# A change to a kernel

A Trainium2 kernel in raw Bass. Each change is traced through the code before it is run; then its result is given, and at the end why.

## The inputs

From the reference program:

~~~python
kernel_name = 'mk_seq_postln_d1_jaxref_r4_7e9052'
~~~

The reference program's inputs, by name, type and shape:

~~~text
L0_attn_x: float32 [8, 1024, 256]
L0_attn_Wq: float32 [256, 256]
L0_attn_bq: float32 [256]
L0_attn_Wk: float32 [256, 256]
L0_attn_bk: float32 [256]
L0_attn_Wv: float32 [256, 256]
L0_attn_bv: float32 [256]
L0_attn_Wo: float32 [256, 256]
L0_attn_bo: float32 [256]
L0_attn_gamma: float32 [256]
L0_attn_beta: float32 [256]
L0_ffn_w_gate: float32 [704, 256]
L0_ffn_w_up: float32 [704, 256]
L0_ffn_w_down: float32 [256, 704]
~~~

## The kernel

This version passes the check below. Parts that the changes do not touch are left out, as marked.

~~~python
from contextlib import ExitStack
import concourse.bass as bass
from concourse import mybir
F32 = mybir.dt.float32
F32R = mybir.dt.float32r
F16 = mybir.dt.float16
BF16 = mybir.dt.bfloat16
U16 = mybir.dt.uint16
ALU = mybir.AluOpType
ACT = mybir.ActivationFunctionType
AX = mybir.AxisListType
P = 128
BLK = 16
HD = 16
EPS_K = 1e-6
EPS_LN = 1e-5
SCALE_MIN = 1e-12
NUDGE = 1.0 + 2.0 ** -21
F16_ONE = 2.0 ** -14
ROUND_HALF = 256.0
ROUND_MASK = 0xFE00
def after(eng, sem, count):
    if count > 0:
        eng.wait_ge(sem, count)
def build(nc, x, Wq, bq, Wk, bk, Wv, bv, Wo, bo, gamma, beta, w_gate, w_up, w_down, out):
    B, S, D = x.shape
    I = w_gate.shape[0]
    KT = D // P
    TPB = S // P
    T = B * TPB
    NP = T // 2
    PPB = TPB // 2
    LAG = 4
    VW = D + I
    VB, VC = VW // BLK, 8
    XC = D // P
    HC = VC - XC
    G0, G1 = 512, I - 512
    RW, RN = 64, VW // 64
    XR = D // RW
# ... lines 41 to 43 left out
    x_plus = nc.dram_tensor("x_plus_scratch", (NP, P, 4 * D), F32, kind="Internal").ap()
    with ExitStack() as ctx:
        def sb(name, shape, dt=F32):
            return ctx.enter_context(nc.sbuf_tensor(name, shape, dt))
        def sem(name):
            return ctx.enter_context(nc.semaphore(name))
        resid = sb("resid", [P, T, D])
# ... lines 51 to 73 left out
        ve, nm = (sb(n, [P, 3]) for n in ("ve", "nm"))
        rstd, nmr = (sb(n, [P, 2, 3]) for n in ("rstd", "nmr"))
        ARENA = 10200
        arena = sb("arena", [P, ARENA])
        at = [0]
        def take(words):
            at[0] += words
            assert at[0] <= ARENA, at[0]
            return arena[:, at[0] - words:at[0]]
        xin = take(TPB * D).rearrange("p (j d) -> p j d", d=D)
        vb = take(3 * 2 * D).rearrange("p (r j c) -> p r j c", r=3, j=2)
        kexp = take(2 * D).rearrange("p (j c) -> p j c", j=2)
        ksq = take(2 * D)
        kf = take(2 * 2 * D).rearrange("p (s n) -> p s n", s=2)
        khat = take(2 * 2 * D).rearrange("p (s n) -> p s n", s=2)
        kvt = take(KT * P).rearrange("p (m d) -> p m d", m=KT)
        qr = take(512)
        qe = take(2 * 512).rearrange("p (s n) -> p s n", s=2)
        ssq, se, seed = (take(64).rearrange("p (s n) -> p s n", s=2) for _ in range(3))
        klog, na, nb, ncb, knorm = (take(32) for _ in range(5))
        at[0] = 0
        am = take(2 * RN * 5).rearrange("p (s r c) -> p s r c", s=2, c=5)
        sn, s14, inv = (take(2 * VB).rearrange("p (s n) -> p s n", s=2) for _ in range(3))
        vy = take(2 * VW).rearrange("p (s n) -> p s n", s=2)
        vqb = take(RN * (RW + 2)).bitcast(U16).rearrange("p (s r c) -> p s r c", s=2, c=RW + 2)
        vqc = take(VW).rearrange("p (s n) -> p s n", s=2)
        va = take(2 * VC * P).rearrange("p (s n) -> p s n", s=2)
        gact = take(I)
        h = take(2 * I).rearrange("p (s n) -> p s n", s=2)
        r3 = take(2 * D).rearrange("p (s d) -> p s d", s=2)
        ob = take(2 * 2 * D).rearrange("p (s j d) -> p s j d", s=2, j=2)
        scratch = resid[:, :, :].rearrange("p t d -> p (t d)")
        NW = 2 * I * D // P + D * I // P
        end = T * D
        wraw = scratch[:, end - NW:end]
        wqn = scratch[:, end - NW - NW // 2:end - NW].bitcast(F16)
        o = end - NW - NW // 2 - NW
        wy = scratch[:, o:o + NW]
        wkv_st = scratch[:, o - 1536:o - 512].rearrange("p (k n) -> p k n", k=KT)
        wq_st = scratch[:, o - 512:o].rearrange("p (k n) -> p k n", k=KT)
        NB = NW // BLK
        wam, wsn, ws14, winv = (lnbuf[:, i * NB:(i + 1) * NB] for i in range(4))
        rows_st = lnbuf[0:2, 4 * NB:4 * NB + D + P]
        def halves(y):
            return y.bitcast(BF16).rearrange("p (n two) -> p n two", two=2)[:, :, 1]
        def blocks(a):
            return a.rearrange("p (g e) -> p g e", e=BLK)
        def each(a):
            return a.unsqueeze(2).broadcast_to([P, a.shape[1], BLK])
        def lines(a):
            return a.rearrange("p (r c) -> p r c", c=RW)
        xT_hi, xT_lo = (a[:, :].rearrange("p (k n) -> p k n", k=KT) for a in (actT_hi, actT_lo))
        vT_hi, vT_lo = (a[:, :].rearrange("p (s c n) -> p s c n", s=2, c=VC) for a in (actT_hi, actT_lo))
        def f32(a):
            return a.bitcast(F32)
        ps = ctx.enter_context(nc.psum_tensor("banks", [P, 8, 512], F32))
        X_BANK, KV_ACC, KV_BANK, Q_BANK = 0, 1, 2, 6
        G_BANK, U_BANK, GU_BANK, T_BANK, AT_BANK, DN_BANK = 6, 7, 0, 4, 2, (3, 1)
# ... lines 132 to 135 left out
        rows_zero, rows_st_s, rows_hi_s, rows_lo_s, rows_s = sem("rows_zero"), sem("rows_whole"), sem("rows_hi"), sem("rows_lo"), sem("rows_done")
        w_amax, w_nudged, w_scale_s, w_scaled, w_f16, w_half, w_rounded, w_deq = (
            sem(n) for n in ("w_amax", "w_nudged", "w_scales", "w_scaled", "w_f16", "w_half", "w_rounded", "w_deq"))
        wT_ps, wT_hi, wT_lo = sem("wT_ps"), sem("wT_hi"), sem("wT_lo")
        x_in = [sem(f"x_in{i}") for i in range(PPB)]
        xT_ps, xT_hi_s, xT_lo_s = sem("xT_ps"), sem("xT_hi_done"), sem("xT_lo_done")
        kv_ps, k_exp, k_feat, v_s, k_sq, k_ssq, k_se, k_log, k_seed = (
            sem(n) for n in ("kv_ps", "k_exp", "k_feat", "v_done", "k_sq", "k_ssq", "k_se", "k_log", "k_seed"))
        nw_a, nw_b, nw_c, k_norm, k_hat = (sem(n) for n in ("newton_a", "newton_b", "newton_c", "k_norm", "k_hat"))
        kv_acc, kvt_s, mo_ps, mo_sb = sem("kv_acc"), sem("kvt_done"), sem("mo_ps"), sem("mo_sb")
        q_ps, q_r, q_e, q_feat = sem("q_ps"), sem("q_relu"), sem("q_exp"), sem("q_feat")
        xb_s = sem("x_plus_done")
        xs_out = [sem(f"xs_out{i}") for i in range(2)]
        phase_a = sem("phase_a")
        xs_in = [sem(f"xs_in{i}") for i in range(2)]
        o_ps, y1_s, st_s, agg_s, ve_s, nm_s, pow_s, root_s, z1_s, zg_s, w1_s, x1_s, mv_set = (
            sem(n) for n in ("o_ps", "y1_done", "st_done", "aggregated", "ve_done", "nmean_done", "pow_done", "roots_done",
                             "z1_done", "zg_done", "w1_done", "x1_done", "mv_set"))
        am_s, sn_s, scale_s, scaled, f16_s, half_s, round_s, deq_s, pad_s = (
            sem(n) for n in ("amax", "nudged", "scales", "scaled", "f16", "half", "rounded", "dequantised", "pad"))
        vT_ps, vT_hi_s, vT_lo_s = sem("vT_ps"), sem("vT_hi"), sem("vT_lo")
        gu_ps, g_act, h_s = sem("gu_ps"), sem("g_act"), sem("h_done")
        dn_ps, r3_s, ob_s = sem("dn_ps"), sem("r3_done"), sem("ob_done")
        stored = [sem(f"stored{i}") for i in range(2)]
        GU_TILES = 2 * I // P
        DW = KT * I
        CW = 384
        NCH = NW // CW
        CH = [(c * CW, (c + 1) * CW) for c in range(NCH)]
        WG = []
        for n in range(KT):
            for k0, k1 in ((0, 4), (4, 6)):
                cols = [n * I + k * P for k in range(k0, k1)]
                WG.append((cols, wd_hi[:, k0:k1, n * P:(n + 1) * P], wd_lo[:, k0:k1, n * P:(n + 1) * P]))
        for i0, i1 in ((0, 4), (4, 8), (8, GU_TILES)):
            for k in range(KT):
                cols = [DW + i * D + k * P for i in range(i0, i1)]
                WG.append((cols, wgu_hi[:, k, i0 * P:i1 * P], wgu_lo[:, k, i0 * P:i1 * P]))
        WG_STEP = {5 + g if g < 4 else 6 + g: g for g in range(len(WG))}
        def wg_view(g):
            cols, hi, _ = WG[g]
            v = ps[:, X_BANK, 0:len(cols) * P]
            return v if len(hi.shape) == 2 else v.rearrange("p (k n) -> p k n", n=P)
        def wg_chunks(g):
            return (max(WG[g][0]) + P - 1) // CW + 1
        def there(t):
            return 0 <= t < T
        def pair(p):
            return 0 <= p < NP
        def joint(n):
            return there(n) or there(n - LAG)
        def columns(n):
            return 0 if there(n) else D, VW if there(n - LAG) else D
        def chunks(n):
            return 0 if there(n) else XC, VC if there(n - LAG) else XC
        def bank_chunks(n):
            c0, c1 = chunks(n)
            return [(ps[:, T_BANK + a // 4, a % 4 * P:(a % 4 + b - a) * P].rearrange("p (k n) -> p k n", n=P), a, b)
                    for a, b in ((c0, min(c1, 4)), (4, c1)) if a < b]
        def kv_banks(p):
            return KV_BANK + 2 * (p % 2)
        def aggregated(t):
            return sum(min(max(c, 0), T) for c in (t + 9, t + 7, t - 4))
        def rooted(t):
            return t + 8
        FIRST, LAST = -9, T + 5
        MERGE = NP - 1
        TAIL = 5
        block = ctx.enter_context(nc.Block())
        @block.sync
        def _(sp):
            def load_x(p):
                b, r = p // PPB, p % PPB
                sp.dma_start(xin[:, 2 * r:2 * r + 2, :],
                             x_rows[b * P:(b + 1) * P, 2 * r * D:(2 * r + 2) * D]).then_inc(x_in[r], 16)
# ... lines 211 to 216 left out
            load_x(3)
            gu = wraw[:, DW:NW].rearrange("p (i d) -> p i d", d=D)
            whole, part = I // P, I % P
            sp.dma_start(wraw[:, 0:DW].rearrange("p (n c) -> p n c", n=KT),
                         w_down.rearrange("(n p) c -> p n c", p=P)).then_inc(wffn_in, 16)
            sp.dma_start(gu[:, 0:whole, :], w_gate[0:whole * P, :].rearrange("(i p) d -> p i d", p=P)).then_inc(wffn_in, 16)
# ... lines 223 to 234 left out
            for t in range(FIRST, LAST + 2):
                if (t + 9) % 2 == 0 and pair((t + 9) // 2):
                    q = (t + 9) // 2
                    after(sp, w1_s, 2 * q - 2)
                    sp.dma_start(xs[:, q % 2, :, :, :].rearrange("p j k d -> p (j k d)"), x_plus[q]).then_inc(xs_in[q % 2], 16)
                if t % 2 == 0 and pair((t - 8) // 2):
                    r = (t - 8) // 2
                    sp.wait_ge(ob_s, 2 * r + 2)
# ... lines 243 to 247 left out
        def _(pe):
            def split_product(dst, stat, mov, n, begun=False, shared=False):
                for k in range(n):
                    (sh, sl), (mh, ml) = stat(k), mov(k)
                    nc.tensor.matmul(dst, sl, mh, start=(k == 0 and not begun), stop=False, skip_group_check=shared)
                    nc.tensor.matmul(dst, sh, ml, start=False, stop=False, skip_group_check=shared)
                    last = nc.tensor.matmul(dst, sh, mh, start=False, stop=(k == n - 1), skip_group_check=shared)
                return last
            def x_transpose(p):
                r = p % PPB
                pe.wait_ge(x_in[r], 16 * (p // PPB + 1))
                after(pe, xT_lo_s, p)
                for k in range(KT):
                    for jj in range(2):
                        last = nc.tensor.transpose(ps[:, X_BANK, (2 * k + jj) * P:(2 * k + jj + 1) * P],
                                                   xin[:, 2 * r + jj, k * P:(k + 1) * P], ident[:, :])
                last.then_inc(xT_ps, 1)
            def kv_project(p):
                pe.wait_ge(xT_lo_s, p + 1)
                after(pe, k_feat, p - 1)
                after(pe, v_s, p - 1)
                for jj in range(2):
                    bank = kv_banks(p) + jj
                    c = slice((p % PPB) * 2 * P + jj * P, (p % PPB) * 2 * P + (jj + 1) * P)
                    nc.tensor.matmul(ps[:, bank, 0:D], rows[:, D:], rows[:, 0:D], start=True, stop=False,
                                     skip_group_check=True)
                    last = split_product(ps[:, bank, :], lambda k: (xT_hi[:, k, c], xT_lo[:, k, c]),
                                         lambda k: (wkv_hi[:, k, :], wkv_lo[:, k, :]), KT, begun=True, shared=True)
                last.then_inc(kv_ps, 1)
            def kv_accumulate(p):
# ... lines 278 to 281 left out
                for jj in range(2):
                    for m in range(KT):
                        c = slice(m * P, (m + 1) * P)
                        last = nc.tensor.matmul(ps[:, KV_ACC, c], vb[:, p % 3, jj, c],
                                                khat[:, p % 2, jj * D + m * P:jj * D + (m + 1) * P],
                                                start=(p % PPB == 0 and jj == 0 and m == 0),
                                                stop=(p % PPB == PPB - 1 and jj == 1), skip_group_check=True)
                last.then_inc(kv_acc, 1)
            def q_project(u):
                g, m = u // KT, u % KT
                pe.wait_ge(xT_lo_s, 2 * g + 2)
                after(pe, q_feat, u - 1)
                if m == 0:
                    after(pe, mo_sb, (u - 6) // 4 + 1 if u >= 6 else 0)
                c = slice((g % 2) * 512, (g % 2 + 1) * 512)
                split_product(ps[:, Q_BANK + m, :],
                              lambda k: (wq_hi[:, k, m * P:(m + 1) * P], wq_lo[:, k, m * P:(m + 1) * P]),
                              lambda k: (xT_hi[:, k, c], xT_lo[:, k, c]), KT).then_inc(q_ps, 1)
            def kv_out(b):
                pe.wait_ge(kvt_s, b + 1)
                pe.wait_ge(q_feat, min(4 * b + 5, NP - 1))
                for m in range(KT):
                    last = nc.tensor.matmul(ps[:, Q_BANK, m * D:(m + 1) * D], kvt[:, m, :], wo_sb[:, m, :],
                                            start=True, stop=True)
                last.then_inc(mo_ps, 1)
            def weights_turn(g):
                pe.wait_ge(w_deq, wg_chunks(g))
                after(pe, wT_lo, g)
                for i, c in enumerate(WG[g][0]):
                    last = nc.tensor.transpose(ps[:, X_BANK, i * P:(i + 1) * P], wraw[:, c:c + P], ident[:, :])
                last.then_inc(wT_ps, 1)
            def first(p):
                if pair(p + 1):
                    if p - 1 in WG_STEP:
                        pe.wait_ge(wT_lo, WG_STEP[p - 1] + 1)
                    x_transpose(p + 1)
                if p == 0:
                    pe.wait_ge(watt_lo, 1)
                    pe.wait_ge(rows_s, 2)
                if pair(p):
                    kv_project(p)
                if p in WG_STEP:
                    pe.wait_ge(xT_lo_s, p + 2)
                    weights_turn(WG_STEP[p])
                if pair(p - 2):
                    kv_accumulate(p - 2)
                if p == 1:
                    pe.wait_ge(watt_lo, 2)
                if pair(p - 1):
                    q_project(p - 1)
                if p >= 6 and (p - 6) % PPB == 0:
                    kv_out((p - 6) // PPB)
            def attend(u):
                pe.wait_ge(mo_sb, u // TPB + 1)
                pe.wait_ge(q_feat, 2 * (u // 4) + 2)
                after(pe, y1_s, u)
                if u == 0:
                    pe.wait_ge(k_feat, MERGE)
                    pe.wait_ge(v_s, MERGE)
                for m in range(KT):
                    last = nc.tensor.matmul(ps[:, AT_BANK, 0:D], resid[:, u, m * P:(m + 1) * P], mo[:, u // TPB, m, :],
                                            start=(m == 0), stop=(m == KT - 1))
                last.then_inc(o_ps, 1)
            def gate_up(t, part):
                s = t % 2
                if part < 2:
                    after(pe, h_s, 2 * t - 1)
                    c = slice(part * I, part * I + G0)
                    split_product(ps[:, (G_BANK, U_BANK)[part], :], lambda k: (vT_hi[:, s, k, :], vT_lo[:, s, k, :]),
                                  lambda k: (wgu_hi[:, k, c], wgu_lo[:, k, c]), KT).then_inc(gu_ps, 1)
                else:
                    after(pe, h_s, 2 * t)
                    tails = [w[:, :, :].rearrange("p k (w c) -> p k w c", w=2)[:, :, :, G0:I] for w in (wgu_hi, wgu_lo)]
# ... lines 355 to 357 left out
            def turn(n):
                c0, c1 = chunks(n)
                pe.wait_ge(deq_s, n + 1)
                after(pe, vT_lo_s, n)
                for c in range(c0, c1):
                    last = nc.tensor.transpose(ps[:, T_BANK + c // 4, (c % 4) * P:(c % 4 + 1) * P],
                                               va[:, n % 2, c * P:(c + 1) * P], ident[:, :])
                last.then_inc(vT_ps, 1)
            def down(t):
                s = (t + LAG) % 2
                after(pe, r3_s, t - 1)
                split_product(ps[:, DN_BANK[t % 2], 0:D],
                              lambda k: (vT_hi[:, s, XC + k, :], vT_lo[:, s, XC + k, :]),
                              lambda k: (wd_hi[:, k, :], wd_lo[:, k, :]), HC).then_inc(dn_ps, 1)
            def step(t):
                if joint(t):
                    pe.wait_ge(vT_lo_s, t + 1)
# ... lines 375 to 388 left out
            for p in range(-1, MERGE + TAIL):
                first(p)
                if p >= MERGE:
                    step(FIRST + p - MERGE)
            nc.tensor.drain().then_inc(phase_a, 1)
            for t in range(FIRST + TAIL, LAST + 1):
                step(t)
        @block.scalar
        def _(act):
            act.dma_start(rows_st[:, 0:D], bk.partition_broadcast(2)).then_inc(rows_in, 16)
            act.dma_start(bv_b[:, :], bv.partition_broadcast(P)).then_inc(consts_in, 16)
            act.dma_start(bq_c[:, :], bq.rearrange("(m p) -> p m", p=P), allow_slow_non_contiguous=True).then_inc(consts_in, 16)
            act.dma_start(bo_b[:, :], bo.partition_broadcast(P)).then_inc(consts_in, 16)
            act.dma_start(beta_b[:, :], beta.partition_broadcast(P)).then_inc(consts_in, 16)
            act.dma_start(wo_sb[:, :, :], Wo.rearrange("(k p) n -> p k n", p=P)).then_inc(consts_in, 16)
            act.dma_start(gamma_b[:, :], gamma.partition_broadcast(P)).then_inc(consts_in, 16)
            nc.scalar.preload_act_table_set("natural_log_exp_and_others")
            def x_high(p):
                act.wait_ge(xT_ps, p + 1)
                c = slice((p % PPB) * 2 * P, (p % PPB + 1) * 2 * P)
                nc.scalar.activation(xT_hi[:, :, c], ps[:, X_BANK, :].rearrange("p (k n) -> p k n", k=KT),
                                     ACT.Copy).then_inc(xT_hi_s, 1)
            def w_f16_chunk(c):
                a, b = CH[c]
                act.wait_ge(w_scaled, c + 1)
                nc.scalar.activation(wqn[:, a:b], halves(wy[:, a:b]), ACT.Copy, scale=F16_ONE).then_inc(w_f16, 1)
            def weights_high(g):
                act.wait_ge(wT_ps, g + 1)
                nc.scalar.activation(WG[g][1], wg_view(g), ACT.Copy).then_inc(wT_hi, 1)
            def k_seeds(p):
                act.wait_ge(k_ssq, p + 1)
                after(act, k_norm, p - 1)
                nc.scalar.activation(klog, ssq[:, p % 2, :], ACT.Ln, bias=eps_k[:, :]).then_inc(k_log, 1)
                nc.scalar.activation(se[:, p % 2, :], ssq[:, p % 2, :], ACT.Identity, bias=eps_k[:, :]).then_inc(k_se, 1)
                act.wait_ge(k_log, p + 1)
                nc.scalar.activation(seed[:, p % 2, :], klog, ACT.Exp, scale=-0.5).then_inc(k_seed, 1)
            def q_maps(u):
                act.wait_ge(q_ps, u + 1)
                after(act, q_e, u)
                m = u % KT
                nc.scalar.activation(qr, ps[:, Q_BANK + m, :], ACT.Relu, bias=bq_neg[:, m:m + 1], scale=-1.0).then_inc(q_r, 1)
                act.wait_ge(q_r, u + 1)
                after(act, q_feat, u - 1)
                nc.scalar.activation(qe[:, u % 2, :], qr, ACT.Exp, scale=-1.0).then_inc(q_e, 1)
            def k_exps(p):
                act.wait_ge(kv_ps, p + 1)
                after(act, k_feat, p)
                b = kv_banks(p)
                nc.scalar.activation(kexp, ps[:, b:b + 2, 0:D], ACT.Exp, bias=mone[:, :]).then_inc(k_exp, 1)
            def k_squares(p):
                act.wait_ge(k_feat, p + 1)
                after(act, k_ssq, p)
                nc.scalar.activation(ksq, kf[:, p % 2, :], ACT.Square).then_inc(k_sq, 1)
            def kv_out_copy(b):
                act.wait_ge(mo_ps, b + 1)
                nc.scalar.activation(mo[:, b, :, :], ps[:, Q_BANK, :].rearrange("p (m d) -> p m d", m=KT),
                                     ACT.Copy).then_inc(mo_sb, 1)
            def first(p):
                if pair(p + 1):
                    x_high(p + 1)
                if p == -1:
                    act.wait_ge(rows_st_s, 1)
                    nc.scalar.activation(rows_hi[:, :], rows_st, ACT.Copy).then_inc(rows_hi_s, 1)
                    act.wait_ge(wk_in, 16)
                    act.wait_ge(wv_in, 16)
                    nc.scalar.activation(wkv_hi[:, :, :], wkv_st, ACT.Copy).then_inc(watt_hi, 1)
                    act.wait_ge(wq_in, 16)
                    nc.scalar.activation(wq_hi[:, :, :], wq_st, ACT.Copy).then_inc(watt_hi, 1)
                    act.wait_ge(cols_set, 2)
                    act.wait_ge(small_set, 4)
                if p >= 7 and (p - 7) % PPB == 0:
                    kv_out_copy((p - 7) // PPB)
                if pair(p - 1):
                    k_seeds(p - 1)
                if pair(p - 2):
                    q_maps(p - 2)
                if pair(p):
                    k_exps(p)
                if p in WG_STEP:
                    weights_high(WG_STEP[p])
                if 0 <= p - 2 < NCH:
                    w_f16_chunk(p - 2)
                if pair(p):
                    k_squares(p)
            def to_f16(n):
                a, b = columns(n)
                act.wait_ge(scaled, n + 1)
                after(act, round_s, n - 1)
                nc.scalar.activation(vqb[:, n % 2, a // RW:b // RW, 0:RW].bitcast(F16), lines(halves(vy[:, n % 2, a:b])),
                                     ACT.Copy, scale=F16_ONE).then_inc(f16_s, 1)
            def add_half(n):
                a, b = columns(n)
                act.wait_ge(f16_s, n + 1)
                q = vqb[:, n % 2, a // RW:b // RW, 0:RW]
                nc.scalar.activation(q, q, ACT.Copy, bias=ROUND_HALF).then_inc(half_s, 1)
            def high(n):
                act.wait_ge(vT_ps, n + 1)
                parts = bank_chunks(n)
                for view, a, b in parts:
                    nc.scalar.activation(vT_hi[:, n % 2, a:b, :], view, ACT.Copy).then_inc(vT_hi_s, 3 - len(parts))
            def silu(t, part):
                act.wait_ge(gu_ps, 3 * t + (1, 3)[part])
                after(act, h_s, 2 * t + part - 1)
                if part == 0:
                    nc.scalar.activation(gact[:, 0:G0], ps[:, G_BANK, :], ACT.Silu).then_inc(g_act, 1)
                else:
                    nc.scalar.activation(gact[:, G0:I], ps[:, GU_BANK, 0:G1], ACT.Silu).then_inc(g_act, 1)
            def ln1_apply(u, t):
                act.wait_ge(root_s, rooted(t))
                after(act, w1_s, u - 1)
                nc.scalar.activation(z1[:, u % 2, :], y1[:, u % 2, :], ACT.Identity, scale=rstd[:, t % 2, 0:1],
                                     bias=nmr[:, t % 2, 0:1]).then_inc(z1_s, 1)
            def ln2_apply(u, t):
                act.wait_ge(root_s, rooted(t))
                nc.scalar.activation(resid[:, u, :], w1[:, u % 3, :], ACT.Identity, scale=rstd[:, t % 2, 1:2],
                                     bias=nmr[:, t % 2, 1:2]).then_inc(x1_s, 1)
            def ln3_apply(u, t):
                act.wait_ge(root_s, rooted(t))
                if u % 2 == 0:
                    after(act, stored[u // 2 % 2], u // 4 * 16)
                nc.scalar.activation(ob[:, u // 2 % 2, u % 2, :], r3[:, u % 2, :], ACT.Identity, scale=rstd[:, t % 2, 2:3],
                                     bias=nmr[:, t % 2, 2:3]).then_inc(ob_s, 1)
            def step(t):
                if there(t):
                    silu(t, 0)
# ... lines 514 to 526 left out
            for p in range(-1, MERGE + TAIL):
                first(p)
                if p >= MERGE:
                    step(FIRST + p - MERGE)
            nc.scalar.drain().then_inc(phase_a, 1)
            nc.scalar.preload_act_table_set("silu_and_others")
            for t in range(FIRST + TAIL, LAST + 2):
                step(t)
        @block.vector
        def _(dve):
# ... lines 537 to 544 left out
            nc.vector.memset(eps_v[:, 0:1], EPS_K).then_inc(mv_set, 1)
            def x_low(p):
                dve.wait_ge(xT_hi_s, p + 1)
                c = slice((p % PPB) * 2 * P, (p % PPB + 1) * 2 * P)
                nc.vector.tensor_tensor(xT_lo[:, :, c], ps[:, X_BANK, :].rearrange("p (k n) -> p k n", k=KT),
                                        f32(xT_hi[:, :, c]), ALU.subtract).then_inc(xT_lo_s, 1)
            def scales_of(a, sn_, s14_, inv_, sem_sn, sem_sc, v):
                nc.vector.tensor_scalar(sn_, a, NUDGE / 6.0, SCALE_MIN * NUDGE, ALU.mult, ALU.max).then_inc(sem_sn, 1)
                nc.vector.tensor_scalar(s14_, a, 1.0 / 6.0 / F16_ONE, SCALE_MIN / F16_ONE, ALU.mult, ALU.max)
                dve.wait_ge(sem_sn, v)
                nc.vector.reciprocal(inv_, sn_).then_inc(sem_sc, 1)
            def w_scales(c):
                g = slice(CH[c][0] // BLK, CH[c][1] // BLK)
                dve.wait_ge(wffn_in, 5 * 16)
                nc.vector.tensor_reduce(wam[:, g], blocks(wraw[:, CH[c][0]:CH[c][1]]), AX.X, ALU.max,
                                        apply_absolute_value=True).then_inc(w_amax, 1)
                dve.wait_ge(w_amax, c + 1)
                scales_of(wam[:, g], wsn[:, g], ws14[:, g], winv[:, g], w_nudged, w_scale_s, c + 1)
            def w_round(c):
                dve.wait_ge(w_f16, c + 1)
                q = wqn[:, CH[c][0]:CH[c][1]].bitcast(U16)
                nc.vector.tensor_scalar(q, q, ROUND_HALF, None, ALU.add).then_inc(w_half, 1)
                dve.wait_ge(w_half, c + 1)
                nc.vector.tensor_scalar(q, q, ROUND_MASK, None, ALU.bitwise_and).then_inc(w_rounded, 1)
            def weights_low(g):
                dve.wait_ge(wT_hi, g + 1)
                nc.vector.tensor_tensor(WG[g][2], wg_view(g), f32(WG[g][1]), ALU.subtract).then_inc(wT_lo, 1)
            def q_features(u):
                g, m = u // KT, u % KT
                dve.wait_ge(q_e, u + 1)
                nc.vector.scalar_tensor_tensor(out=resid[:, 4 * g:4 * g + 4, m * P:(m + 1) * P],
                                               in0=ps[:, Q_BANK + m, :].rearrange("p (j n) -> p j n", n=P),
                                               scalar=bq_one[:, m:m + 1],
                                               in1=qe[:, u % 2, :].rearrange("p (j n) -> p j n", n=P),
                                               op0=ALU.add, op1=ALU.max).then_inc(q_feat, 1)
            def k_features(p):
                dve.wait_ge(k_exp, p + 1)
                after(dve, k_hat, p - 1)
                b = kv_banks(p)
                nc.vector.scalar_tensor_tensor(out=kf[:, p % 2, :].rearrange("p (j c) -> p j c", j=2), in0=kexp, scalar=1.0,
                                               in1=ps[:, b:b + 2, 0:D], op0=ALU.min, op1=ALU.max).then_inc(k_feat, 1)
            def v_bias(p):
                after(dve, kv_acc, p - 2)
                b = kv_banks(p)
                nc.vector.tensor_tensor(vb[:, p % 3, :, :], ps[:, b:b + 2, D:2 * D],
                                        bv_b[:, :].unsqueeze(1).broadcast_to([P, 2, D]), ALU.add).then_inc(v_s, 1)
            def k_sums(p):
                dve.wait_ge(k_sq, p + 1)
                after(dve, k_seed, p - 1)
                after(dve, k_se, p - 1)
                nc.vector.tensor_reduce(ssq[:, p % 2, :], ksq.rearrange("p (g e) -> p g e", e=HD), AX.X,
                                        ALU.add).then_inc(k_ssq, 1)
            def mask_heads(b):
                dve.wait_ge(kv_acc, PPB * (b + 1))
                after(dve, mo_ps, b)
                nc.vector.tensor_tensor(kvt, ps[:, KV_ACC, 0:KT * P].rearrange("p (m d) -> p m d", m=KT),
                                        headmask[:, :].unsqueeze(1).broadcast_to([P, KT, P]), ALU.mult).then_inc(kvt_s, 1)
            def first(p):
                if pair(p + 1):
                    x_low(p + 1)
                if p == -1:
                    dve.wait_ge(rows_hi_s, 1)
                    dve.wait_ge(rows_zero, 1)
                    nc.vector.tensor_tensor(rows[0:2, 0:D], rows_st[:, 0:D], f32(rows_hi[:, 0:D]),
                                            ALU.subtract).then_inc(rows_lo_s, 1)
                    nc.vector.tensor_copy(rows[0:2, D:], f32(rows_hi[:, D:])).then_inc(rows_s, 1)
                    dve.wait_ge(rows_lo_s, 1)
                    nc.vector.tensor_copy(rows[0:1, 0:D], f32(rows_hi[0:1, 0:D])).then_inc(rows_s, 1)
                    for i, (lo, hi, stage) in enumerate(((wkv_lo, wkv_hi, wkv_st), (wq_lo, wq_hi, wq_st))):
                        dve.wait_ge(watt_hi, i + 1)
                        nc.vector.tensor_tensor(lo[:, :, :], stage, f32(hi[:, :, :]), ALU.subtract).then_inc(watt_lo, 1)
                    dve.wait_ge(consts_set, 4)
                if p >= 6 and (p - 6) % PPB == 0:
                    mask_heads((p - 6) // PPB)
                if pair(p - 2):
                    q_features(p - 2)
                if pair(p):
                    k_features(p)
                    v_bias(p)
                if p in WG_STEP:
                    weights_low(WG_STEP[p])
                if 0 <= p < NCH:
                    w_scales(p)
                if 0 <= p - 3 < NCH:
                    w_round(p - 3)
                if pair(p):
                    k_sums(p)
            def amax_x(n):
                dve.wait_ge(x1_s, n + 1)
                after(dve, scale_s, n - 1)
                nc.vector.tensor_reduce(am[:, n % 2, 0:XR, 0:4], resid[:, n, :].rearrange("p (r c e) -> p r c e", c=4, e=BLK),
                                        AX.X, ALU.max, apply_absolute_value=True).then_inc(am_s, 1 if there(n - LAG) else 2)
            def amax_h(n):
                dve.wait_ge(h_s, 2 * (n - LAG) + 2)
                after(dve, scale_s, n - 1)
                nc.vector.tensor_reduce(am[:, n % 2, XR:RN, 0:4],
                                        h[:, n % 2, :].rearrange("p (r c e) -> p r c e", c=4, e=BLK),
                                        AX.X, ALU.max, apply_absolute_value=True).then_inc(am_s, 1 if there(n) else 2)
            def joint_scales(n):
                s = n % 2
                a, b = columns(n)
                r = slice(a // RW, b // RW)
                g = slice(a // BLK, b // BLK)
                dve.wait_ge(am_s, 2 * n + 2)
                after(dve, deq_s, n - 1)
                four = [v[:, s, g].rearrange("p (r c) -> p r c", c=4) for v in (sn, s14)]
                nc.vector.tensor_scalar(four[0], am[:, s, r, 0:4], NUDGE / 6.0, SCALE_MIN * NUDGE, ALU.mult,
                                        ALU.max).then_inc(sn_s, 1)
                nc.vector.tensor_scalar(four[1], am[:, s, r, 0:4], 1.0 / 6.0 / F16_ONE, SCALE_MIN / F16_ONE, ALU.mult, ALU.max)
                dve.wait_ge(sn_s, n + 1)
                nc.vector.reciprocal(inv[:, s, g], sn[:, s, g]).then_inc(scale_s, 1)
            def cut(n):
                a, b = columns(n)
                dve.wait_ge(half_s, n + 1)
                after(dve, deq_s, n - 1)
                nc.vector.tensor_scalar(lines(vqc[:, n % 2, :].bitcast(U16)[:, a:b]), vqb[:, n % 2, a // RW:b // RW, 0:RW],
                                        ROUND_MASK, None, ALU.bitwise_and).then_inc(round_s, 1)
            def low(n):
                parts = bank_chunks(n)
                for i, (view, a, b) in enumerate(parts):
                    dve.wait_ge(vT_hi_s, 2 * n + 1 + i)
                    last = nc.vector.tensor_tensor(vT_lo[:, n % 2, a:b, :], view, f32(vT_hi[:, n % 2, a:b, :]), ALU.subtract)
                last.then_inc(vT_lo_s, 1)
            def gated(t, part):
                dve.wait_ge(g_act, 2 * t + part + 1)
                if part == 0:
                    dve.wait_ge(gu_ps, 3 * t + 2)
                    if there(t - 2):
                        dve.wait_ge(scaled, t + 3)
                    nc.vector.tensor_tensor(h[:, t % 2, 0:G0], gact[:, 0:G0], ps[:, U_BANK, :], ALU.mult).then_inc(h_s, 1)
                else:
                    nc.vector.tensor_tensor(h[:, t % 2, G0:I], gact[:, G0:I], ps[:, GU_BANK, G1:2 * G1],
                                            ALU.mult).then_inc(h_s, 1)
            def residual(u):
                dve.wait_ge(dn_ps, u + 1)
                after(dve, ob_s, u - 1)
                nc.vector.tensor_tensor(r3[:, u % 2, :], ps[:, DN_BANK[u % 2], 0:D], resid[:, u, :], ALU.add).then_inc(r3_s, 1)
            def ln1_sum(u):
                dve.wait_ge(o_ps, u + 1)
                dve.wait_ge(xs_in[u // 2 % 2], 16 * (u // 4 + 1))
                after(dve, z1_s, u - 1)
                nc.vector.tensor_tensor(y1[:, u % 2, :], ps[:, AT_BANK, 0:D], xs[:, u // 2 % 2, u % 2, 0, :],
                                        ALU.add).then_inc(y1_s, 1)
            def aggregate(i, t, count):
                dve.wait_ge(st_s, count)
                nc.vector.bn_aggr(mv[:, (t + 1) % 2, i, :], st[:, i, :]).then_inc(agg_s, 1)
            def step(t):
                n1, n2, n3 = there(t + 8), there(t + 6), there(t - 5)
                have = aggregated(t - 1)
# ... lines 694 to 731 left out
            dve.wait_ge(small_set, 4)
            nc.vector.tensor_scalar(rows_st[:, 0:D], rows_st[:, 0:D], 1.0, None, ALU.add).then_inc(rows_st_s, 1)
            dve.wait_ge(consts_in, 6 * 16)
            nc.vector.tensor_scalar(bq_neg[:, :], bq_c[:, :], -1.0, None, ALU.mult).then_inc(cols_set, 1)
            nc.vector.tensor_scalar(bq_one[:, :], bq_c[:, :], 1.0, None, ALU.add).then_inc(cols_set, 1)
            for p in range(-1, MERGE + TAIL):
                first(p)
                if p >= MERGE:
                    step(FIRST + p - MERGE)
            nc.vector.drain().then_inc(phase_a, 1)
            for t in range(FIRST + TAIL, LAST + 1):
                step(t)
        @block.gpsimd
        def _(pool):
            nc.gpsimd.memset(ident[:, :], 0.0).then_inc(consts_set, 1)
            pool.wait_ge(consts_set, 1)
            nc.gpsimd.affine_select(out=ident[:, :], in_=ident[:, :], compare_op=ALU.not_equal, fill=1.0, base=0,
                                    pattern=[[-1, P]], channel_multiplier=1).then_inc(consts_set, 1)
            pool.wait_ge(consts_set, 2)
            nc.gpsimd.memset(headmask[:, :], 1.0).then_inc(mask_s, 1)
            hm = headmask[:, :].rearrange("p (g e) -> p g e", e=HD)
            pool.wait_ge(mask_s, 1)
            nc.gpsimd.affine_select(out=hm, in_=hm, compare_op=ALU.is_ge, fill=0.0, base=0,
                                    pattern=[[-HD, P // HD], [0, HD]], channel_multiplier=1).then_inc(mask_s, 1)
            pool.wait_ge(mask_s, 2)
            nc.gpsimd.affine_select(out=hm, in_=hm, compare_op=ALU.is_ge, fill=0.0, base=HD - 1,
                                    pattern=[[HD, P // HD], [0, HD]], channel_multiplier=-1).then_inc(consts_set, 2)
            def w_scaled_chunk(c):
                a, b = CH[c]
                pool.wait_ge(w_scale_s, c + 1)
                nc.gpsimd.tensor_tensor(blocks(wy[:, a:b]), blocks(wraw[:, a:b]), each(winv[:, a // BLK:b // BLK]),
                                        ALU.mult).then_inc(w_scaled, 1)
            def w_deq_chunk(c):
                a, b = CH[c]
                pool.wait_ge(w_rounded, c + 1)
                pool.wait_ge(w_scaled, c + 1)
                nc.gpsimd.tensor_tensor(blocks(wraw[:, a:b]), blocks(wqn[:, a:b]), each(ws14[:, a // BLK:b // BLK]),
                                        ALU.mult).then_inc(w_deq, 1)
            def k_newton(p):
                s = p % 2
                pool.wait_ge(k_seed, p + 1)
                pool.wait_ge(k_se, p + 1)
                nc.gpsimd.tensor_tensor(na, se[:, s, :], seed[:, s, :], ALU.mult).then_inc(nw_a, 1)
                pool.wait_ge(nw_a, p + 1)
                nc.gpsimd.tensor_tensor(nb, na, seed[:, s, :], ALU.mult).then_inc(nw_b, 1)
                pool.wait_ge(nw_b, p + 1)
                nc.gpsimd.tensor_scalar(ncb, nb, -0.5, 1.5, ALU.mult, ALU.add).then_inc(nw_c, 1)
                pool.wait_ge(nw_c, p + 1)
                after(pool, k_hat, p)
                nc.gpsimd.tensor_tensor(knorm, ncb, seed[:, s, :], ALU.mult).then_inc(k_norm, 1)
            def k_normalise(p):
                pool.wait_ge(k_norm, p + 1)
                pool.wait_ge(k_feat, p + 1)
                after(pool, kv_acc, p - 1)
                nc.gpsimd.tensor_tensor(blocks(khat[:, p % 2, :]), blocks(kf[:, p % 2, :]), each(knorm),
                                        ALU.mult).then_inc(k_hat, 1)
            def x_biases(p):
                r = p % PPB
                pool.wait_ge(x_in[r], 16 * (p // PPB + 1))
                after(pool, xs_out[p % 2], 16 * (p // 2))
                for kind, row in enumerate((bo_b, beta_b)):
                    nc.gpsimd.tensor_tensor(xs[:, p % 2, :, kind, :], xin[:, 2 * r:2 * r + 2, :],
                                            row[:, :].unsqueeze(1).broadcast_to([P, 2, D]), ALU.add).then_inc(xb_s, 1)
            def first(p):
                if pair(p - 1):
                    k_newton(p - 1)
                    k_normalise(p - 1)
                if p == 0:
                    pool.wait_ge(consts_in, 6 * 16)
                if pair(p):
                    x_biases(p)
                if 0 <= p - 1 < NCH:
                    w_scaled_chunk(p - 1)
                if 0 <= p - 3 < NCH:
                    w_deq_chunk(p - 3)
            def roots(t):
                s = t % 2
                pool.wait_ge(agg_s, aggregated(t - 1))
                after(pool, z1_s, min(t + 6, T))
                after(pool, x1_s, min(t + 4, T))
                after(pool, ob_s, t - 7)
                after(pool, root_s, rooted(t - 1))
                nc.gpsimd.tensor_tensor(ve[:, :], mv[:, s, :, 1], eps_v[:, :], ALU.add).then_inc(ve_s, 1)
                nc.gpsimd.tensor_tensor(nm[:, :], mv[:, s, :, 0], mone[:, :].broadcast_to([P, 3]), ALU.mult).then_inc(nm_s, 1)
                pool.wait_ge(ve_s, rooted(t))
                nc.gpsimd.tensor_tensor(rstd[:, s, :], ve[:, :], mhalf[:, :].broadcast_to([P, 3]), ALU.pow).then_inc(pow_s, 1)
                pool.wait_ge(pow_s, rooted(t))
                pool.wait_ge(nm_s, rooted(t))
                nc.gpsimd.tensor_tensor(nmr[:, s, :], nm[:, :], rstd[:, s, :], ALU.mult).then_inc(root_s, 1)
            def over_scales(n):
                s = n % 2
                pool.wait_ge(scale_s, n + 1)
                after(pool, f16_s, n - 1)
                if there(n - LAG):
                    last = nc.gpsimd.tensor_tensor(blocks(vy[:, s, D:VW]), blocks(h[:, s, :]), each(inv[:, s, D // BLK:VB]),
                                                   ALU.mult)
                if there(n):
                    last = nc.gpsimd.tensor_tensor(blocks(vy[:, s, 0:D]), blocks(resid[:, n, :]), each(inv[:, s, 0:D // BLK]),
                                                   ALU.mult)
                last.then_inc(scaled, 1)
            def ln1_affine(u):
                pool.wait_ge(z1_s, u + 1)
                nc.gpsimd.tensor_tensor(z1[:, u % 2, :], z1[:, u % 2, :], gamma_b[:, :], ALU.mult).then_inc(zg_s, 1)
                pool.wait_ge(zg_s, u + 1)
                pool.wait_ge(xs_in[u // 2 % 2], 16 * (u // 4 + 1))
                after(pool, x1_s, u - 2)
                nc.gpsimd.tensor_tensor(w1[:, u % 3, :], z1[:, u % 2, :], xs[:, u // 2 % 2, u % 2, 1, :],
                                        ALU.add).then_inc(w1_s, 1)
            def dequantise(n):
                a, b = columns(n)
                pool.wait_ge(round_s, n + 1)
                after(pool, vT_ps, n - 1)
                nc.gpsimd.tensor_tensor(blocks(va[:, n % 2, a:b]), blocks(vqc[:, n % 2, :].bitcast(F16)[:, a:b]),
                                        each(s14[:, n % 2, a // BLK:b // BLK]), ALU.mult).then_inc(deq_s, 1)
            def step(t):
                if t > FIRST + 1:
                    roots(t)
                if joint(t + 3):
                    over_scales(t + 3)
                if there(t + 7):
                    ln1_affine(t + 7)
                if joint(t + 2):
                    dequantise(t + 2)
            for p in range(-1, MERGE + TAIL):
                first(p)
                if p >= MERGE:
                    step(FIRST + p - MERGE)
            nc.gpsimd.drain().then_inc(phase_a, 1)
            for t in range(FIRST + TAIL, LAST + 2):
                step(t)
_INS = ["L0_attn_x", "L0_attn_Wq", "L0_attn_bq", "L0_attn_Wk", "L0_attn_bk", "L0_attn_Wv", "L0_attn_bv", "L0_attn_Wo",
        "L0_attn_bo", "L0_attn_gamma", "L0_attn_beta", "L0_ffn_w_gate", "L0_ffn_w_up", "L0_ffn_w_down"]
def kernel(**inputs):
# ... lines 865 to 870 left out
    for name in _INS:
        a = _np.ascontiguousarray(inputs[name])
        arrays[f"in_{name}_dram"] = a
        args.append(nc.dram_tensor(f"in_{name}_dram", a.shape, _mybir.dt.from_np(a.dtype), kind="ExternalInput").ap())
    shape = inputs["L0_attn_x"].shape
    args.append(nc.dram_tensor("out_dram", shape, _mybir.dt.float32, kind="ExternalOutput").ap())
    build(nc, *args)
    r = _run(nc, [arrays], core_ids=[0])
    return r.results[0]["out_dram"]
~~~

## The check

Each version is built for the chip and then run in the instruction-level simulator with its race detector on. The run must end, and the outputs must be finite and agree with the reference within bounds. A version can fail by a data race, a semaphore race, a deadlock, NaN or inf, wrong values, a read of memory that it has not written, or a refusal by the build. The simulator fills memory that was never written with NaN and refuses most reads of bytes that still belong to an earlier tile. The race detector takes semaphore waits and drains, with what follows from them, as order. Queue order serves between TensorE's matmuls and transposes, except in the row-tile case below; on another engine it does not order a compute instruction's write after an earlier compute instruction's read, whatever the distance. It also counts as data races, when nothing orders them, two engines on one PSUM bank and 32-partition quadrant, reads included; two matmuls from different row tiles of one tiling mode into one bank and quadrant; and two Pool instructions in which different Q7 cores both read or both write the same 16 partitions, the cores being counted from each operand's start partition. A wait on an engine's compute instruction covers its earlier compute instructions. Most reads of SBUF or PSUM bytes last written under another tensor's name are refused, padding included.

## Change 1, to the kernel above

~~~diff
--- before.py
+++ after.py
@@ -106,9 +106,10 @@
         NW = 2 * I * D // P + D * I // P
         end = T * D
         wraw = scratch[:, end - NW:end]
-        wqn = scratch[:, end - NW - NW // 2:end - NW].bitcast(F16)
-        o = end - NW - NW // 2 - NW
-        wy = scratch[:, o:o + NW]
+        CW = 384
+        o = end - NW - 3 * CW
+        wqn = scratch[:, o:o + CW].bitcast(F16).rearrange("p (s n) -> p s n", s=2)
+        wy = scratch[:, o + CW:end - NW].rearrange("p (s n) -> p s n", s=2)
         wkv_st = scratch[:, o - 1536:o - 512].rearrange("p (k n) -> p k n", k=KT)
         wq_st = scratch[:, o - 512:o].rearrange("p (k n) -> p k n", k=KT)
         NB = NW // BLK
@@ -159,7 +160,6 @@
         stored = [sem(f"stored{i}") for i in range(2)]
         GU_TILES = 2 * I // P
         DW = KT * I
-        CW = 384
         NCH = NW // CW
         CH = [(c * CW, (c + 1) * CW) for c in range(NCH)]
         WG = []
@@ -171,13 +171,19 @@
             for k in range(KT):
                 cols = [DW + i * D + k * P for i in range(i0, i1)]
                 WG.append((cols, wgu_hi[:, k, i0 * P:i1 * P], wgu_lo[:, k, i0 * P:i1 * P]))
-        WG_STEP = {5 + g if g < 4 else 6 + g: g for g in range(len(WG))}
+        PACE = 2
+        WG_STEP = {}
+        for g, (cols, _, _) in enumerate(WG):
+            ready = PACE * ((max(cols) + P - 1) // CW) + 4
+            WG_STEP[max([ready] + [step + 1 for step in WG_STEP])] = g
         def wg_view(g):
             cols, hi, _ = WG[g]
             v = ps[:, X_BANK, 0:len(cols) * P]
             return v if len(hi.shape) == 2 else v.rearrange("p (k n) -> p k n", n=P)
         def wg_chunks(g):
             return (max(WG[g][0]) + P - 1) // CW + 1
+        def chunk_at(step):
+            return step // PACE if step % PACE == 0 and 0 <= step // PACE < NCH else None
         def there(t):
             return 0 <= t < T
         def pair(p):
@@ -411,7 +417,8 @@
             def w_f16_chunk(c):
                 a, b = CH[c]
                 act.wait_ge(w_scaled, c + 1)
-                nc.scalar.activation(wqn[:, a:b], halves(wy[:, a:b]), ACT.Copy, scale=F16_ONE).then_inc(w_f16, 1)
+                after(act, w_deq, c - 1)
+                nc.scalar.activation(wqn[:, c % 2, :], halves(wy[:, c % 2, :]), ACT.Copy, scale=F16_ONE).then_inc(w_f16, 1)
             def weights_high(g):
                 act.wait_ge(wT_ps, g + 1)
                 nc.scalar.activation(WG[g][1], wg_view(g), ACT.Copy).then_inc(wT_hi, 1)
@@ -466,8 +473,8 @@
                     k_exps(p)
                 if p in WG_STEP:
                     weights_high(WG_STEP[p])
-                if 0 <= p - 2 < NCH:
-                    w_f16_chunk(p - 2)
+                if chunk_at(p - 2) is not None:
+                    w_f16_chunk(chunk_at(p - 2))
                 if pair(p):
                     k_squares(p)
             def to_f16(n):
@@ -562,7 +569,7 @@
                 scales_of(wam[:, g], wsn[:, g], ws14[:, g], winv[:, g], w_nudged, w_scale_s, c + 1)
             def w_round(c):
                 dve.wait_ge(w_f16, c + 1)
-                q = wqn[:, CH[c][0]:CH[c][1]].bitcast(U16)
+                q = wqn[:, c % 2, :].bitcast(U16)
                 nc.vector.tensor_scalar(q, q, ROUND_HALF, None, ALU.add).then_inc(w_half, 1)
                 dve.wait_ge(w_half, c + 1)
                 nc.vector.tensor_scalar(q, q, ROUND_MASK, None, ALU.bitwise_and).then_inc(w_rounded, 1)
@@ -623,10 +630,10 @@
                     v_bias(p)
                 if p in WG_STEP:
                     weights_low(WG_STEP[p])
-                if 0 <= p < NCH:
-                    w_scales(p)
-                if 0 <= p - 3 < NCH:
-                    w_round(p - 3)
+                if chunk_at(p) is not None:
+                    w_scales(chunk_at(p))
+                if chunk_at(p - 3) is not None:
+                    w_round(chunk_at(p - 3))
                 if pair(p):
                     k_sums(p)
             def amax_x(n):
@@ -759,13 +766,14 @@
             def w_scaled_chunk(c):
                 a, b = CH[c]
                 pool.wait_ge(w_scale_s, c + 1)
-                nc.gpsimd.tensor_tensor(blocks(wy[:, a:b]), blocks(wraw[:, a:b]), each(winv[:, a // BLK:b // BLK]),
+                after(pool, w_f16, c - 1)
+                nc.gpsimd.tensor_tensor(blocks(wy[:, c % 2, :]), blocks(wraw[:, a:b]), each(winv[:, a // BLK:b // BLK]),
                                         ALU.mult).then_inc(w_scaled, 1)
             def w_deq_chunk(c):
                 a, b = CH[c]
                 pool.wait_ge(w_rounded, c + 1)
                 pool.wait_ge(w_scaled, c + 1)
-                nc.gpsimd.tensor_tensor(blocks(wraw[:, a:b]), blocks(wqn[:, a:b]), each(ws14[:, a // BLK:b // BLK]),
+                nc.gpsimd.tensor_tensor(blocks(wraw[:, a:b]), blocks(wqn[:, c % 2, :]), each(ws14[:, a // BLK:b // BLK]),
                                         ALU.mult).then_inc(w_deq, 1)
             def k_newton(p):
                 s = p % 2
@@ -800,10 +808,10 @@
                     pool.wait_ge(consts_in, 6 * 16)
                 if pair(p):
                     x_biases(p)
-                if 0 <= p - 1 < NCH:
-                    w_scaled_chunk(p - 1)
-                if 0 <= p - 3 < NCH:
-                    w_deq_chunk(p - 3)
+                if chunk_at(p - 1) is not None:
+                    w_scaled_chunk(chunk_at(p - 1))
+                if chunk_at(p - 3) is not None:
+                    w_deq_chunk(chunk_at(p - 3))
             def roots(t):
                 s = t % 2
                 pool.wait_ge(agg_s, aggregated(t - 1))
~~~

### Trace

1. The hunks, in order.
 - Layout: `wqn` becomes two fp16 slots of CW, `wy` two fp32 slots of CW. Both stay in `scratch`, a view of `resid`. `o` moves up, and with it `wkv_st` and `wq_st`.
 - `CW = 384` moves earlier.
 - `PACE = 2`, a computed `WG_STEP`, and `chunk_at` set new step numbers.
 - `w_f16_chunk`: slot `c % 2`, new `after(act, w_deq, c - 1)`. The ACT call site uses `chunk_at(p - 2)`.
 - `w_round`: slot `c % 2`. The DVE call sites use `chunk_at(p)` and `chunk_at(p - 3)`.
 - `w_scaled_chunk`: slot `c % 2`, new `after(pool, w_f16, c - 1)`. `w_deq_chunk`: slot `c % 2`. The Pool call sites use `chunk_at(p - 1)` and `chunk_at(p - 3)`.

2. Shapes. `ps[:, bank, 0:D]` beside `D:2 * D` in a 512-word bank gives D=256, KT=2. The `(4, 6)` groups give I=768. So NW=3072+1536=4608 words, NCH=12, DW=1536. `c = slice((g % 2) * 512, ...)` and `load_x(3)` fit PPB=4, TPB=8. The old layout needed 4608+2304+4608+1536=13056 words inside T·256, so T is at least 51, and a multiple of 8. B=8, T=64, NP=32 is the natural size: resid takes 64 KiB. B=16 would need 128 KiB for resid, 40 for the arena, 34 for the split FFN weights and 16 for actT, over the roughly 208 KiB the Trainium skill's SBUF page gives as usable. The allocations of lines 51 to 73 are left out; T=64 is inferred.

3. New addresses in `scratch`, end=16384. `wraw` is 11776..16384. `o = 16384 - 4608 - 1152 = 10624`. `wqn` is 10624..11008: slot 0 10624..10816, slot 1 10816..11008. `wy` is 11008..11776: slot 0 11008..11392, slot 1 11392..11776. `wkv_st` is 9088..10112, `wq_st` 10112..10624. Sizes match the two-slot views, and 384 fp16 occupy 192 words.

4. Schedule. `chunk_at` runs chunk c at step 2c (scales), 2c+1 (scaled), 2c+2 (f16), 2c+3 (round and deq). Chunk 0: 0,1,2,3. Chunk 6: 12,13,14,15. Chunk 11: 22,23,24,25. The ten `WG` groups have last chunks 1,1,3,3,6,6,8,9,11,11, so `ready` is 6,6,10,10,16,16,20,22,26,26, and `WG_STEP` holds 6,7,10,11,16,17,20,22,26,27. The loops reach p=MERGE+TAIL-1=35, so every group is issued.

5. Can the new waits deadlock? `after(act, w_f16...)` for chunk c needs deq of chunk c-2, issued on Pool at step 2c-1, before ACT's step 2c+2. `after(pool, w_f16, c - 1)` needs f16 of chunk c-2, at ACT step 2c-2, before Pool's step 2c+1. `weights_turn(8)` at step 26 needs w_deq 12, issued at Pool step 25. At step 27 `xT_lo_s` must reach 29, and x_low(28) is in step 27 ahead of the turn's wait, on an engine not held by it. Each wait points backwards, so no cycle arises here.

6. Slot reuse among the weight stages. Writing `wy` slot c%2 follows f16(c-2) by `after(pool, w_f16, c - 1)`. Writing `wqn` slot c%2 follows deq(c-2) by `after(act, w_deq, c - 1)`. Between rounding and dequantising, `pool.wait_ge(w_rounded, c + 1)` stands. Among themselves the two slots are ordered.

7. Who else writes these bytes? `scratch` is `resid`, and `q_features(u)` writes `resid[:, 4 * g:4 * g + 4, m * P:(m + 1) * P]` at step u+2. First trip: u=0 writes rows 0..3, words below 1024, far from staging. For `wq_st` and `wkv_st` (9088..10624): g=8 starts at u=16, step 18, long after `watt_lo`; those close. For `wraw`: g=11 begins at u=22, step 24, when chunks 0 and 1 (11776..12544) have been turned, by step 10; chunk 6 starts at 14080, met at step 28 or later, after its last turn, by step 21. The last chunk, 16000..16384, meets g=15 at step 32, after step 27.

8. The same question for `wqn` and `wy`. They lie in rows 41.5 to 46, hence g=10 (words 10240..11264, u=20 and 21, steps 22 and 23) and g=11 (steps 24 and 25). Yet the weight stages use both slots until step 25. Concretely, `q_features(20)` with m=0 writes 10240..10368, 10496..10624, 10752..10880 and 11008..11136. The third range crosses both `wqn` slots and the fourth is the start of `wy` slot 0.

9. Chunk 10 against it: `w_scaled_chunk(10)` writes `wy` slot 0, 11008..11392, on Pool in step 21; `w_f16_chunk(10)` reads it on ACT in step 22 and writes `wqn` slot 0. Does a wait order them? `q_features(20)` waits `dve.wait_ge(q_e, 21)`. In ACT's `first(22)`, `q_maps(p - 2)` is issued before `w_f16_chunk(chunk_at(p - 2))`, so that wait covers f16(9) at step 20 but not f16(10). ACT in turn waits `w_scaled` 11, a Pool signal that says nothing of DVE's write. The access pair is thus unordered in both directions at that point.

10. Could another DVE wait before it cover Pool's write? In step 22 DVE has `x_low(23)`, reaching back through PE to `x_in` of pair 23, whose load's guard lies in left-out lines. The last turn before it, at step 20, waits w_deq 9, chunk 8. `k_features(21)`, `weights_low(7)` and their waits follow `q_features(20)`. No printed wait covers w_scaled 11 or deq(9), which reads `wqn` slot 1 (10816..10880 included). Nor could any help f16(10), as it comes later on ACT than the signal DVE uses.

11. The consequence goes beyond timing. `w_round(10)` and chunk 11's f16 at step 24 still write `wqn` after rows 42 and 43 were filled with q features, and `w_scaled_chunk(11)` writes `wy` slot 1 (row 44 onward) in step 23, before g=11. Chunk 11's f16 output in slot 1, 10816..11008, overwrites finished features of rows 42, which `attend(42)` reads later. Values would be wrong too.

12. The old layout for contrast: chunk 11's stages ended at step 14, when `q_features` had reached only u=12, g=6 (words to 7168), and the chunks in reach were already finished. Halving the pace while moving the buffers sets the new collision.

13. Weighing. Deadlock, build and slot reuse look sound. The overlap of `q_features(20)` with `wy` slot 0 and `wqn` is unordered on every schedule with T=64, and the race detector meets it before the final comparison of values. The forecast is a data race in `resid`; the remaining doubt is the inferred T, since a longer batch would move g=10 clear.

Verdict before the run: it fails with a data race (chance of passing: 7 in 100).

### Result

The version failed with a data race.

~~~text
RaceCondition: Single-core race (core 0)
WRITE(resid) without proper synchronization with prior op WRITE(resid) which is DVE instruction #204, but this WRITE is only synchronized with DVE instructions through #201.
Prior Instruction I-7786 : DVE TensorScalarPtr wait:S[q_exp]>=21 out=[dt.float32@resid_set+10240:[[16384, 128], [256, 4], [1, 128]]] in=[dt.float32@banks_set+3072:[[4096, 128], [1, 512]], dt.float32@bq_one_set:[[2, 128], [1, 1]], dt.float32@arena_set+7424:[[10200, 128], [1, 512]]] op0=AluOpType.add reverse0=False op1=AluOpType.max reverse1=False apply_transpose=False is_tensor_scalar_addr=False is_scalar_tensor_tensor=True is_tensor_tensor_scan=False negate_second_output=False  update:S[q_feat]++1
Current Instruction I-5723 : ACT Activation wait:S[w_deq]>=9 out=[dt.float16@resid_set+22016:[[32768, 128], [1, 384]]] in=[dt.bfloat16@resid_set+22785:[[32768, 128], [2, 384]], 0, 0.00006103515625, 0] func=ActivationFunctionType.Copy  update:S[w_f16]++1
~~~

## Why change 1 failed

Another version passed the same check. Against the failing version:

~~~diff
--- before.py
+++ after.py
@@ -91,6 +91,7 @@
         qe = take(2 * 512).rearrange("p (s n) -> p s n", s=2)
         ssq, se, seed = (take(64).rearrange("p (s n) -> p s n", s=2) for _ in range(3))
         klog, na, nb, ncb, knorm = (take(32) for _ in range(5))
+        w_words = take(3 * 384)
         at[0] = 0
         am = take(2 * RN * 5).rearrange("p (s r c) -> p s r c", s=2, c=5)
         sn, s14, inv = (take(2 * VB).rearrange("p (s n) -> p s n", s=2) for _ in range(3))
@@ -107,9 +108,9 @@
         end = T * D
         wraw = scratch[:, end - NW:end]
         CW = 384
-        o = end - NW - 3 * CW
-        wqn = scratch[:, o:o + CW].bitcast(F16).rearrange("p (s n) -> p s n", s=2)
-        wy = scratch[:, o + CW:end - NW].rearrange("p (s n) -> p s n", s=2)
+        o = end - NW
+        wqn = w_words[:, 0:CW].bitcast(F16).rearrange("p (s n) -> p s n", s=2)
+        wy = w_words[:, CW:3 * CW].rearrange("p (s n) -> p s n", s=2)
         wkv_st = scratch[:, o - 1536:o - 512].rearrange("p (k n) -> p k n", k=KT)
         wq_st = scratch[:, o - 512:o].rearrange("p (k n) -> p k n", k=KT)
         NB = NW // BLK
~~~

The message gives `o`: `wqn` slot 0 starts at fp16 element 22016, word 11008, and the `wy` read at bf16 22785 lies in word 11392. So NW is 16384 - 12160 = 4224, I is 704, and there are 11 chunks. At `PACE = 2`, `w_f16_chunk(10)` falls in step 22 and writes words 11008..11200. In the same step DVE runs `q_features(20)`, whose four runs start at 10240; the fourth is 11008..11136, in row 43 of `resid`. The signal for DVE's wait `q_e` 21 is raised ahead of the f16 instruction on ACT, and ACT's waits (`w_scaled` 11, `w_deq` 9) do not reach that DVE instruction, as the message says. The check's rule that unordered writes by two engines to the same bytes are a race decides it.

In the earlier kernel the old pace finished chunk 10 by step 13, and `wqn` began at word 10048, while features had reached only 6144 or so.

The repair's `w_words` takes both buffers out of `resid`: that cures it. The arena's first set of slices, before `at[0] = 0`, then ends at 9952 of 10200 words. A chip would be harmed (not run): the architecture page says unsynchronised access is a real hazard, and `w_round(10)`, issued after `q_features(21)`, rewrites row 43's feature words anyway.

The trace in hindsight. The forecast was right. Steps 8 and 9 decided it, naming `q_features(20)` and f16(10), the reported pair. T=64, inferred in step 2, is confirmed by the 16384-word row. Step 2, "So NW=3072+1536=4608 words, NCH=12": 4224 and 11, with I 704 for 768, DW 1408 for 1536, and 12096 words for the old layout's 13056 (T at least 48). Step 3, "= 10624": 11008, so the starting addresses in steps 3 and 7 lie 384 words too low, except the last chunk's 16000; step 7's conclusions hold. Step 4, "Chunk 11: 22,23,24,25": chunk 10 is last, at 20 to 23. Its groups' last chunks are 1,1,3,3,5,6,8,8,10,10 and `WG_STEP` holds 6,7,10,11,14,16,20,21,24,25. Step 5, "`weights_turn(8)` at step 26 needs w_deq 12": step 24 and 11, after Pool step 23; its "`after(act, w_f16...)`" is `after(act, w_deq, c - 1)`. Step 8, "rows 41.5 to 46": 43 to 47.5; "until step 25": 23; "The third range crosses both `wqn` slots": it lies below both; "the fourth is the start of `wy` slot 0": it lies in `wqn` slot 0, and step 13's overlap with `wy` slot 0 does not exist. Step 9, "writes `wy` slot 0, 11008..11392": 11392..11776. Step 10, "(10816..10880 included)": slot 1 is 11200..11392. Its `k_features(21)` and `weights_low(7)` run in step 21, before `q_features(20)`, and the last turn before it is at step 21, though also on `w_deq` 9. Step 11, "Chunk 11's f16 output": none exists, nor does `w_scaled_chunk(11)`; row 43, not 42, is hit, by `w_round(10)`, and the passing version no longer overwrites it. Step 12, "ended at step 14": 13.

To carry over. When a change slows a staged pipeline and moves its scratch inside a buffer that another engine fills progressively, derive the addresses from every printed shape and check at which step the filler reaches each slot.
